# A change to a kernel

A Trainium2 kernel in Tile for eight cores. Each change is traced through the code before it is run; then its result is given, and at the end why.

## The inputs

From the reference program:

~~~python
kernel_name = 'mk_hybrid_d1_jaxref_r4_f88e99'
~~~

The reference program's inputs, by name, type and shape, before any split over the cores:

~~~text
L0_attn_a_x: bfloat16 [8, 1024, 256]
L0_attn_a_ln_w: bfloat16 [256]
L0_attn_a_ln_b: bfloat16 [256]
L0_attn_a_Wq: bfloat16 [256, 256]
L0_attn_a_Wk: bfloat16 [256, 256]
L0_attn_a_Wv: bfloat16 [256, 512]
L0_attn_a_Wg: bfloat16 [256, 512]
L0_attn_a_g_norm_w: bfloat16 [128]
L0_attn_a_Wo: bfloat16 [512, 256]
L0_attn_b_wq: bfloat16 [256, 256]
L0_attn_b_bq: bfloat16 [256]
L0_attn_b_wk: bfloat16 [256, 256]
L0_attn_b_bk: bfloat16 [256]
L0_attn_b_wv: bfloat16 [256, 256]
L0_attn_b_bv: bfloat16 [256]
L0_attn_b_wo: bfloat16 [256, 256]
L0_attn_b_bo: bfloat16 [256]
L0_attn_b_rel_bias: bfloat16 [32, 16]
L0_ffn_W_r: bfloat16 [256, 256]
L0_ffn_W_k: bfloat16 [256, 256]
L0_ffn_W_v: bfloat16 [256, 256]
L0_ffn_mu_r: bfloat16 [256]
L0_ffn_mu_k: bfloat16 [256]
~~~

## The kernel

This version passes the check below. Lines that stand in the diff are not repeated here, as marked.

~~~python
import math
import ml_dtypes
import numpy as np
import concourse.bass as bass
from concourse import mybir
from concourse.libnrt import PhysicalAddress
from concourse.replica_groups import (
    get_dma_mask_from_physical,
    logical_to_physical_core_id,
)
BF = mybir.dt.bfloat16
F32 = mybir.dt.float32
ACT = mybir.ActivationFunctionType
ALU = mybir.AluOpType
EPS = 1e-5
T, D, NB = 1024, 256, 8
bf16 = ml_dtypes.bfloat16
def input_shard_spec():
    return {"L0_attn_a_x": (("core_a", "core_b", "hbm"), None, None)}
def _tables():
    p = np.arange(128)
    t = np.arange(T)
    d = p % 64
    inv = 1.0 / 10000.0 ** (np.arange(0, 64, 2, dtype=np.float64) / 64)
    ang = t[None, :] * inv[d % 32][:, None]
    sign = np.where(d < 32, -1.0, 1.0)[:, None]
    cos, sin = np.cos(ang), np.sin(ang) * sign
    cs = np.zeros((128, NB, 2, 4, 128))
    for s in range(4):
        pair = s % 2
        h = 2 * pair + p // 64
        g = np.log(1.0 - 2.0 ** (-5.0 - h))[:, None] * (t[None, :] + 1)
        w = np.exp(g) * 64**-0.5 if s < 2 else np.exp(-g)
        cs[:, :, 0, s, :] = (cos * w).reshape(128, NB, 128)
        cs[:, :, 1, s, :] = (sin * w).reshape(128, NB, 128)
    ident = np.eye(128)
    flip = np.eye(128)[::-1]
    causal = (p[None, :] >= p[:, None]).astype(np.float64)
    same = (p[:, None] // 32 == p[None, :] // 32).astype(np.float64)
    pick = same * (p[:, None] % 32 < 16) * (p[None, :] % 32 == 16)
    ones = np.ones((128, 1))
    n = np.arange(384) - 127
    bucket = np.where(
        n < 16,
        np.maximum(n, 0),
        np.minimum(
            31,
            16
            + (
                np.log(np.maximum(n, 1).astype(np.float32) / np.float32(16))
                / np.float32(np.log(128 / 16))
                * np.float32(16)
            ).astype(np.int32),
        ),
    )
    oneh = np.zeros((128, 384 + 128))
    oneh[bucket, np.arange(384)] += 1.0
# ... lines 58 to 64 stand in the diff
    v, g, a, pe, sp = nc.vector, nc.gpsimd, nc.scalar, nc.tensor, nc.sync
    out = outs[0]
    cs_np, const_np = _tables()
    cs_d = nc.inline_tensor(cs_np.reshape(128, -1), name="rope_tab")
    const_d = nc.inline_tensor(const_np, name="const_tab")
    NC_ = const_np.shape[1]
    kc_d = nc.dram_tensor("standin_scratch", [4, 128], BF)
    toep_d = nc.dram_tensor("toep_scratch", [16, 384], BF)
    groups = [list(range(8))]
    with (
        tc.sbuf_pool(name="const", bufs=1) as cp,
        tc.sbuf_pool(name="state", bufs=1) as st,
        tc.sbuf_pool(name="ovl", bufs=1) as ov,
        tc.sbuf_pool(name="work", bufs=3) as wk,
        tc.sbuf_pool(name="probs", bufs=4) as pr,
        tc.psum_pool(name="psc", bufs=2) as psc,
        tc.psum_pool(name="pacc", bufs=1) as pacc,
        tc.psum_pool(name="pscr", bufs=3) as pscr,
    ):
        x_all = st.tile([128, NB, D], BF, name="x_all")
        x_in = ins["L0_attn_a_x"][0].rearrange("(n p) d -> p n d", p=128)
# ... lines 86 to 138 stand in the diff
        oneh0 = const[:, 1024:1152]
# ... lines 140 to 162 stand in the diff
            for kt in range(2):
                for dt_ in range(2):
                    pe.transpose(ps[:, kt * 2 + dt_, :], r_[:, dt_, kt * 128:kt * 128 + 128], ident)
            return ps
        def wplain(nm, scale=None):
            ps = wtrans(nm, nm)
            t_ = cp.tile([128, 2, 256], BF, name="T" + nm)
            src = ps[:].rearrange("p (k d) e -> p k (d e)", k=2)
            if scale is None:
                v.tensor_copy(t_[:], src)
            else:
                v.tensor_scalar(t_[:], src, scale, None, ALU.mult)
            return t_
# ... lines 176 to 188 stand in the diff
                    pe.matmul(ps[:, gi:gi + 1], lhsT=sqw[:, kt, gi * 128:gi * 128 + 128], rhs=onec, start=(kt == 0), stop=(kt == 1))
            bsq = wk.tile([128, 4], F32, name="bsq", bufs=1)
            v.tensor_tensor(bsq[:], bqk[:, 4:8], bqk[:, 4:8], ALU.mult)
            nsq = wk.tile([128, 4], BF, name="nsq", bufs=1)
# ... lines 193 to 198 stand in the diff
            g.tensor_tensor(kr_[:], ks[:], phalf[:], ALU.pow)
            kb_ = wk.tile([128, 4], BF, name="krmsb", bufs=1)
            v.tensor_scalar(kb_[:], kr_[:], -2.3 / 3.19, None, ALU.mult)
# ... lines 202 to 207 stand in the diff
            v.tensor_copy(krow[:], pst[:])
            sp.dma_start(kc_d[:], krow[:])
            kbc = wk.tile([128, 16], BF, name="kbc", bufs=1)
# ... lines 211 to 218 stand in the diff
            ta = cp.tile([128, 2, 256], BF, name="A" + nm)
            tb_ = cp.tile([128, 2, 256], BF, name="B" + nm)
# ... lines 221 to 227 stand in the diff
        phalf = cp.tile([128, 4], F32, name="phalf")
        v.memset(phalf[:], 0.5)
        Wc = cp.tile([128, 4, 128], BF, name="Wc")
        onerow = cp.tile([128, 4], BF, name="onerow")
        pickrow = const[:, 1153:1154]
        v.tensor_copy(onerow[:], pickrow.to_broadcast([128, 4]))
        ET = cp.tile([128, 16, 2, 128], BF, name="ET")
        e0 = cp.tile([128, 16], BF, name="e0")
        def setup_bias():
            psv = pscr.tile([16, 384], F32, name="ps_vec", tag="ps")
            pe.matmul(psv[:], lhsT=relb[:], rhs=oneh, start=True, stop=True)
            vec = wk.tile([16, 384], BF, name="vec", bufs=1)
            a.activation(vec[:], psv[:], ACT.Exp)
            sp.dma_start(toep_d[:], vec[:])
            rev = ov.tile([128, 16, 256], BF, name="rev", offset=8192)
            td = toep_d[:]
            sp.dma_start(rev[:], bass.AP(tensor=td.tensor, offset=0, ap=[[1, 128], [384, 16], [1, 256]]))
            for i in range(8):
# ... lines 246 to 255 stand in the diff
        KT = st.tile([128, 4, T], BF, name="KT")
        Qc = st.tile([128, 4, T], BF, name="Qc")
        Qr = [st.tile([128, 16, 128], BF, name=f"Qr{i}") for i in range(2)]
        for i, t_ in enumerate(Qr):
            (v if i % 2 else g).memset(t_[:].rearrange("p h t -> p (h t)").bitcast(F32), 0.0)
        accS = st.tile([128, NB, 272], F32, name="accS")
        Vp = st.tile([128, NB, 16, 17], BF, name="Vp")
        Vf = st.tile([128, NB, 16, 17], BF, name="Vf")
        S32 = st.tile([128, 2, 128], F32, name="S32")
        Sb = st.tile([128, 2, 128], BF, name="Sb")
        qm = [st.tile([128, 2, 2, 128], BF, name=f"qm{i}") for i in range(2)]
        for t_ in qm:
            g.memset(t_[:], 0.0)
        g.memset(Vp[:, :, :, 16:17], 1.0)
        yout = st.tile([128, NB, D], BF, name="yout")
        def ln_stats(src, n):
            st6 = wk.tile([128, 6], F32, name="st6")
            mv = wk.tile([128, 2], F32, name="mv")
            v.bn_stats(st6[:], src)
            v.bn_aggr(mv[:], st6[:])
            return mv
        def rstd_of(mv):
            ve = wk.tile([128, 1], F32, name="ve")
            r_ = wk.tile([128, 1], F32, name="rr")
            v.tensor_scalar(ve[:], mv[:, 1:2], EPS, None, ALU.add)
            g.tensor_tensor(r_[:], ve[:], nhalf[:, 0:1], ALU.pow)
            return r_
        def norm_T(src, tag):
            mv = ln_stats(src, tag)
            r_ = rstd_of(mv)
            xn = wk.tile([128, 256], BF, name="xn")
            v.tensor_scalar(xn[:], src, mv[:, 0:1], r_[:, 0:1], ALU.subtract, ALU.mult)
            ps = pscr.tile([128, 2, 128], BF, name="ps_nT", tag="ps")
# ... lines 289 to 296 stand in the diff
            v.tensor_scalar(ve[:, 0:1], mv[:, 1:2], EPS, None, ALU.add)
            v.tensor_scalar(ve[:, 1:2], mv[:, 1:2], 1.0 + EPS, EPS * EPS, ALU.mult, ALU.add)
# ... lines 299 to 315 stand in the diff
                psq = pscr.tile([128, 4, 128], F32, name="ps_q", tag="ps")[:]
                psr = pscr.tile([128, 4, 128], F32, name="ps_r", tag="ps")[:]
            for ps, w0, w1 in ((psq, wq, wk_), (psr, wqr, wkr)):
                for s in range(4):
# ... lines 320 to 336 stand in the diff
                psv = pscr.tile([128, 512], F32, name="ps_v", tag="ps")[:]
                psg = pscr.tile([128, 512], F32, name="ps_g", tag="ps")[:]
            for kt in range(2):
                pe.matmul(psv, lhsT=nT[:, kt, :], rhs=wv[:, kt, :], start=(kt == 0), stop=(kt == 1))
            vb = wk.tile([128, 512], BF, name="vb")
            a.copy(vb[:], psv)
            for kt in range(2):
                pe.matmul(psg, lhsT=nT[:, kt, :], rhs=wg[:, kt, :], start=(kt == 0), stop=(kt == 1))
            tg = wk.tile([128, 512], BF, name="tg")
            a.activation(tg[:], psg, ACT.Tanh, scale=0.5)
            sg = tg
            v.scalar_tensor_tensor(sg[:], tg[:], 1.0, psg, ALU.add, ALU.mult)
            yield
            psa = pscr.tile([128, 4, 128], F32, name="ps_a", tag="ps")
            for pair in range(2):
                pe.matmul(psa[:, 2 * pair:2 * pair + 2, :].rearrange("p a b -> p (a b)"), lhsT=kT[:, pair, :], rhs=qmt[:, pair].rearrange("p a b -> p (a b)"), start=True, stop=True)
            am = wk.tile([128, 4, 128], BF, name="am")
            v.tensor_tensor(am[:], psa[:], causal.unsqueeze(1).to_broadcast([128, 4, 128]), ALU.mult)
            pso = pscr.tile([128, 4, 128], F32, name="ps_o", tag="ps")
            for h_ in range(4):
                pe.matmul(pso[:, h_, :], lhsT=am[:, h_, :], rhs=vb[:, h_ * 128:h_ * 128 + 128], start=True, stop=(n == 0))
                if n > 0:
                    pe.matmul(pso[:, h_, :], lhsT=qmt[:, h_ // 2, h_ % 2, :], rhs=Sb[:, h_ // 2, :], start=False, stop=True)
            yield
            if n < NB - 1:
                psk = pscr.tile([128, 2, 128], BF, name="ps_k", tag="ps")
                for pair in range(2):
                    pe.transpose(psk[:, pair, :], kT[:, pair, :], ident)
                kt_ = wk.tile([128, 2, 128], BF, name="ktok")
                v.tensor_copy(kt_[:], psk[:])
                psm = pscr.tile([128, 2, 128], F32, name="ps_m", tag="ps")
                for h_ in range(4):
                    o_ = 64 * (h_ % 2)
                    pe.matmul(psm[o_:o_ + 64, h_ // 2, :], lhsT=kt_[:, h_ // 2, o_:o_ + 64], rhs=vb[:, h_ * 128:h_ * 128 + 128], start=True, stop=True)
                if n == 0:
                    v.tensor_copy(S32[:], psm[:])
                else:
                    v.tensor_tensor(S32[:], psm[:], S32[:], ALU.add)
                a.copy(Sb[:], S32[:])
            yield
            ss = wk.tile([128, 4], F32, name="ss")
            sq = wk.tile([128, 512], BF, name="sq", bufs=1)
            for h_ in range(4):
                a.activation(sq[:, h_ * 128:h_ * 128 + 128], pso[:, h_, :], ACT.Square, scale=128.0**-0.5, accum_out=ss[:, h_:h_ + 1])
            sse = wk.tile([128, 4], F32, name="sse")
            ro = wk.tile([128, 4], F32, name="ro")
            v.tensor_scalar(sse[:], ss[:], EPS, None, ALU.add)
            g.tensor_tensor(ro[:], sse[:], nhalf[:], ALU.pow)
            og = wk.tile([128, 4, 128], BF, name="og")
            v.tensor_tensor(og[:].rearrange("p a b -> p (a b)"), pso[:].rearrange("p a b -> p (a b)"), sg[:], ALU.mult)
            ogn = og
            g.tensor_tensor(ogn[:], og[:], ro[:].unsqueeze(2).to_broadcast([128, 4, 128]), ALU.mult)
            yield
            pst = pscr.tile([128, 4, 128], BF, name="ps_ot", tag="ps")
# ... lines 391 to 403 stand in the diff
            ps = norm_T(xin, "f")
            xT = xlT[which]
            v.tensor_copy(xT[:, :, 1 + n * 128:129 + n * 128], ps[:])
            yield
# ... lines 408 to 421 stand in the diff
            kr = wk.tile([128, 2, 128], BF, name="kr")
            k2 = kr
            a.activation(kr[:], psk[:], ACT.Relu)
            v.tensor_tensor(k2[:], kr[:], kr[:], ALU.mult)
# ... lines 426 to 432 stand in the diff
            yield
        def qkv(n, x2):
            ps = norm_T(x2[:], "b")
            xT = wk.tile([128, 2, 128], BF, name="xbT")
            v.tensor_copy(xT[:], ps[:])
            yield
# ... lines 439 to 448 stand in the diff
            a.activation(qa[:], psq[:], ACT.Relu)
            for s in range(4):
                pe.matmul(psq[:, s, :], lhsT=Wc[:, s, :], rhs=qa[:, s, :], start=False, stop=(s == 3), skip_group_check=True)
            v.tensor_tensor(Qc[:, :, tok], psq[:], bqk[:, 0:4].unsqueeze(2).to_broadcast([128, 4, 128]), ALU.add)
# ... lines 453 to 459 stand in the diff
        def load_q(n):
            t_ = Qr[nq[0] % len(Qr)]
            nq[0] += 1
            tv = t_[:].rearrange("p (g r) t -> p g r t", r=4)
            for r in range(4):
                rs_ = slice(32 * r, 32 * r + 32)
                sp.dma_start(tv[rs_, :, r, :], Qc[rs_, :, n * 128:n * 128 + 128])
            return t_
        def wave(J):
            return [(q, [J] if q < 2 * J else list(range(J + 1))) for q in range(2 * J + 2)]
        def group(J, n, kps):
            qt = load_q(n)
            todo = [(kp, hg) for kp in kps for hg in range(4)]
            acc = pacc.tile([128, 512], F32, name="acc")
            held = None
            def pv(kp, hg, p, first, last):
                for i in range(4):
                    h_ = 4 * hg + i
                    for k in range(2):
                        kb = 2 * kp + k
                        vv = Vf if kb > n else Vp
                        pe.matmul(acc[:, h_ * 17:h_ * 17 + 17], lhsT=p[:, i, k, :], rhs=vv[:, kb, h_, :], start=(first and i == 0 and k == 0), stop=(last and i == 3 and k == 1), skip_group_check=True)
            for idx, (kp, hg) in enumerate(todo):
                s = psc.tile([128, 4, 2, 128], F32, name="s")
                for i in range(4):
                    for k in range(2):
                        kb = 2 * kp + k
                        pe.matmul(s[:, i, k, :], lhsT=KT[:, hg, kb * 128:kb * 128 + 128], rhs=qt[:, 4 * hg + i, :], start=True, stop=True, skip_group_check=True)
                p = pr.tile([128, 4, 2, 128], BF, name="p")
                a.activation(p[:].rearrange("p a b c -> p (a b c)"), s[:].rearrange("p a b c -> p (a b c)"), ACT.Exp, scale=0.25)
                hs = slice(4 * hg, 4 * hg + 4)
                if kp == n // 2 and n % 2 == 1:
                    v.tensor_tensor(p[:], p[:], ET[:, hs], ALU.mult)
                elif kp == n // 2:
                    v.tensor_tensor(p[:, :, 0, :], p[:, :, 0, :], ET[:, hs, 1, :], ALU.mult)
                elif n % 2 == 0 and kp == n // 2 - 1:
                    v.tensor_tensor(p[:, :, 1, :], p[:, :, 1, :], ET[:, hs, 0, :], ALU.mult)
                if held is not None:
                    pv(*held, False)
                held = (kp, hg, p, idx == 0)
                yield
            pv(*held, True)
            if n // 2 == J:
                v.tensor_copy(accS[:, n], acc[:, 0:272])
            else:
                v.tensor_tensor(accS[:, n], acc[:, 0:272], accS[:, n], ALU.add)
        def attn_out(n, box):
            av = accS[:, n].rearrange("p (h e) -> p h e", e=17)
            rl = wk.tile([128, 16], F32, name="rl")
            v.reciprocal(rl[:], av[:, :, 16])
            an = wk.tile([128, 16, 16], BF, name="an")
            v.tensor_tensor(an[:], av[:, :, 0:16], rl[:].unsqueeze(2).to_broadcast([128, 16, 16]), ALU.mult)
            ps = pscr.tile([128, 2, 128], BF, name="ps_aT", tag="ps")
            anf = an[:].rearrange("p h e -> p (h e)")
            for kt in range(2):
                pe.transpose(ps[:, kt, :], anf[:, kt * 128:kt * 128 + 128], ident)
            yield
            aT = wk.tile([128, 2, 128], BF, name="aT")
# ... lines 518 to 549 stand in the diff
                for f in list(live):
# ... lines 551 to 556 stand in the diff
        def tail(n):
            box = []
            yield from attn_out(n, box)
            yield from ffn(n, box[0][:], 1, yout[:, n, :])
        def together(main, back, per):
            due = 0.0
            for _ in main:
                due += per
                while due >= 1.0:
                    due -= 1.0
# ... lines 567 to 577 stand in the diff
        with tc.collective(replica_groups=groups, shared_outs=[recv[:]], sems=NB // PIECE) as cc:
            def send(n):
                n0 = n - PIECE + 1
                sp.dma_start(out_v[0, :, n0:n + 1], yout[:, n0:n + 1, :])
                sem = cc.sems[n // PIECE]
                for arm in tc.SwitchCoreId([mybir.EngineType.Pool, mybir.EngineType.SP], n=128):
                    rank = arm.logical % 8
                    if rank == 0:
                        total = 0
                        for r in range(1, 8):
                            src_phys = logical_to_physical_core_id(arm.logical + r, arm.node_id_4)
                            total += bin(get_dma_mask_from_physical(src_phys, arm.pa.phys)).count("1")
                        cc.wait_entry_barrier(synchronizes=[recv[:]])
                        cc.wait_inc(sem, total, acquire=[recv[:, :, n0:n + 1, :]])
                        for r in range(1, 8):
                            sp.dma_start(out_v[r, :, n0:n + 1], recv[:, r, n0:n + 1, :])
                    else:
                        dst_phys = logical_to_physical_core_id(arm.logical - rank, arm.node_id_4)
                        pa = PhysicalAddress.from_phys(dst_phys)
                        cc.remote_dma(recv[:, rank, n0:n + 1, :], yout[:, n0:n + 1, :], remote_sem=sem, pid=pa.pnc, routing_id=pa.rid, dma_engine_mask=get_dma_mask_from_physical(arm.pa.phys, dst_phys))
            def ending(n):
                yield from tail(n)
                if n % PIECE == PIECE - 1:
                    send(n)
            back = iter(())
            for q, kps in wave(3):
                together(group(3, q, kps), back, 2.0 if len(kps) == 1 else 0.6)
                back = ending(q)
            for _ in back:
                pass
~~~

## The check

Each version is built for the chip and then run in the instruction-level simulator with its race detector on. The run must end, and the outputs must be finite and agree with the reference within bounds. A version can fail by a data race, a semaphore race, a deadlock, NaN or inf, wrong values, a read of memory that it has not written, or a refusal by the build. The simulator fills memory that was never written with NaN and refuses most reads of bytes that still belong to an earlier tile. Tile gives a tile its slot at its first write; tiles of one tag take their slots in the order in which the code first writes them, while other ready work may be reordered; a deadlock over slots is found when the kernel is built.

## Change 1, to the kernel above

~~~diff
--- before.py
+++ after.py
@@ -58,7 +58,7 @@
     oneh[31, :384] -= 1.0
     oneh[0, 384:] += 1.0
     oneh[31, 384:] -= 1.0
-    const = np.concatenate([ident, flip, causal, same, pick, oneh, ones, (p % 32 == 16).astype(np.float64)[:, None]], axis=1)
+    const = np.concatenate([ident, causal, flip, same, pick, oneh, ones, (p % 32 == 16).astype(np.float64)[:, None]], axis=1)
     return cs.astype(bf16), const.astype(bf16)
 def kernel(tc, ins, outs):
     nc = tc.nc
@@ -86,53 +86,56 @@
         const = cp.tile([128, NC_], BF, name="const")
         cs = ov.tile([128, NB, 2, 4, 128], BF, name="cs", offset=16384)
         cs_src = cs_d[:].rearrange("p (n c s t) -> p n c s t", n=NB, c=2, s=4)
-        def wload(eng, name, kt, n, off=None):
+        def wload(name, kt, n, off=None):
             if off is None:
                 t_ = cp.tile([128, kt, n], BF, name=name)
             else:
                 t_ = ov.tile([128, kt, n], BF, name=name, offset=off)
-            eng.dma_start(t_[:], ins[name].rearrange("(k p) n -> p k n", p=128))
+            sp.dma_start(t_[:], ins[name].rearrange("(k p) n -> p k n", p=128))
             return t_
+        vrow = ov.tile([16, 128], BF, name="vrow", offset=7168)
+        brow = ov.tile([8, 4, 32], BF, name="brow", offset=7424)
+        g.memset(brow[:], 0.0)
+        relb = cp.tile([128, 16], BF, name="relb")
+        g.memset(relb[:], 0.0)
         sp.dma_start(x_all[:, 0:2], x_in[:, 0:2])
-        a.dma_start(const[:], const_d[:])
-        wq = wload(sp, "L0_attn_a_Wq", 2, 256)
-        wk_ = wload(a, "L0_attn_a_Wk", 2, 256)
+        sp.dma_start(const[:, 0:256], const_d[:, 0:256])
+        wq = wload("L0_attn_a_Wq", 2, 256)
+        wk_ = wload("L0_attn_a_Wk", 2, 256)
+        vecs = [("L0_attn_a_ln_w", 2), ("L0_attn_a_ln_b", 2), ("L0_ffn_mu_r", 2), ("L0_ffn_mu_k", 2), ("L0_attn_a_g_norm_w", 1)]
+        row = 0
+        for nm, k in vecs:
+            sp.dma_start(vrow[row:row + k, :], ins[nm].rearrange("(k p) -> k p", p=128))
+            row += k
         sp.dma_start(cs[:, 0], cs_src[:, 0])
-        lnw = cp.tile([128, 2], BF, name="lnw")
-        lnb = cp.tile([128, 2], BF, name="lnb")
-        gnw = cp.tile([128, 1], BF, name="gnw")
-        a.dma_start(lnw[:], ins["L0_attn_a_ln_w"].rearrange("(k p) -> p k", p=128))
-        a.dma_start(lnb[:], ins["L0_attn_a_ln_b"].rearrange("(k p) -> p k", p=128))
-        wv = wload(sp, "L0_attn_a_Wv", 2, 512)
-        wg = wload(a, "L0_attn_a_Wg", 2, 512)
+        wv = wload("L0_attn_a_Wv", 2, 512)
+        wg = wload("L0_attn_a_Wg", 2, 512)
+        sp.dma_start(cs[:, 1], cs_src[:, 1])
+        raw = {}
+        def rload(i, nm):
+            raw[nm] = wload(nm, 2, 256, off=1024 * i)
+        rload(0, "L0_ffn_W_r")
+        rload(1, "L0_ffn_W_k")
+        rload(2, "L0_ffn_W_v")
+        wo_r = wload("L0_attn_a_Wo", 4, 256)
+        rload(3, "L0_attn_b_wk")
+        rload(4, "L0_attn_b_wq")
+        for i, nm in enumerate(["L0_attn_b_bq", "L0_attn_b_bk"]):
+            sp.dma_start(brow[4 * i:4 * i + 4, :, 0:16], ins[nm].rearrange("(g r i) -> g r i", g=4, r=4))
+        sp.dma_start(const[:, 256:NC_], const_d[:, 256:NC_])
+        sp.dma_start(relb[0:32, :], ins["L0_attn_b_rel_bias"][:, :])
         sp.dma_start(x_all[:, 2:8], x_in[:, 2:8])
-        a.dma_start(gnw[:], ins["L0_attn_a_g_norm_w"].rearrange("(k p) -> p k", p=128))
-        wo_r = wload(sp, "L0_attn_a_Wo", 4, 256)
-        raw = {}
-        for i, nm in enumerate(["L0_ffn_W_r", "L0_ffn_W_k", "L0_ffn_W_v", "L0_attn_b_wq", "L0_attn_b_wk", "L0_attn_b_wv", "L0_attn_b_wo"]):
-            raw[nm] = wload(sp if i % 2 else a, nm, 2, 256, off=1024 * i)
-        mur = cp.tile([128, 2], BF, name="mur")
-        muk = cp.tile([128, 2], BF, name="muk")
-        a.dma_start(mur[:], ins["L0_ffn_mu_r"].rearrange("(k p) -> p k", p=128))
-        a.dma_start(muk[:], ins["L0_ffn_mu_k"].rearrange("(k p) -> p k", p=128))
-        bqk = cp.tile([128, 8], BF, name="bqk")
-        g.memset(bqk[:], 0.0)
-        for i, nm in enumerate(["L0_attn_b_bq", "L0_attn_b_bk"]):
-            bsrc = ins[nm].rearrange("(g r i) -> r i g", g=4, r=4)
-            for r in range(4):
-                (sp if i else a).dma_start(bqk[32 * r:32 * r + 16, 4 * i:4 * i + 4], bsrc[r])
+        sp.dma_start(cs[:, 2:4], cs_src[:, 2:4])
+        rload(5, "L0_attn_b_wv")
         bvb = cp.tile([128, 256], BF, name="bvb")
         bob = cp.tile([128, 256], BF, name="bob")
         sp.dma_start(bvb[:], ins["L0_attn_b_bv"][:].partition_broadcast(128))
-        a.dma_start(bob[:], ins["L0_attn_b_bo"][:].partition_broadcast(128))
-        relb = cp.tile([128, 16], BF, name="relb")
-        g.memset(relb[:], 0.0)
-        sp.dma_start(relb[0:32, :], ins["L0_attn_b_rel_bias"][:, :])
-        for n in range(1, NB):
-            (sp if n % 2 else a).dma_start(cs[:, n], cs_src[:, n])
+        sp.dma_start(bob[:], ins["L0_attn_b_bo"][:].partition_broadcast(128))
+        rload(6, "L0_attn_b_wo")
+        sp.dma_start(cs[:, 4:8], cs_src[:, 4:8])
         ident = const[:, 0:128]
-        flip = const[:, 128:256]
-        causal = const[:, 256:384]
+        causal = const[:, 128:256]
+        flip = const[:, 256:384]
         same = const[:, 384:512]
         pick = const[:, 512:640]
         oneh = const[:, 640:1024]
@@ -140,23 +143,27 @@
         onec = const[:, 1152:1153]
         wqr = cp.tile([128, 2, 256], BF, name="wqr")
         wkr = cp.tile([128, 2, 256], BF, name="wkr")
-        for src, dst in ((wq, wqr), (wk_, wkr)):
+        for src, dst, cp_ in ((wq, wqr, a.copy), (wk_, wkr, g.tensor_copy)):
             sv = src[:].rearrange("p k (h e) -> p (k h) e", e=64)
             dv = dst[:].rearrange("p k (h e) -> p (k h) e", e=64)
-            g.tensor_copy(dv[:, :, 0:32], sv[:, :, 32:64])
-            g.tensor_copy(dv[:, :, 32:64], sv[:, :, 0:32])
-        lnwf = cp.tile([128, 2], F32, name="lnwf")
-        lnbf = cp.tile([128, 2], F32, name="lnbf")
-        v.tensor_copy(lnwf[:], lnw[:])
-        v.tensor_copy(lnbf[:], lnb[:])
-        gnwf = cp.tile([128, 1], F32, name="gnwf")
-        v.tensor_scalar(gnwf[:], gnw[:], 0.5, None, ALU.mult)
+            cp_(dv[:, :, 0:32], sv[:, :, 32:64])
+            cp_(dv[:, :, 32:64], sv[:, :, 0:32])
+        psw = pscr.tile([128, 16], BF, name="ps_vecs", tag="ps")
+        pe.transpose(psw[:, 0:9], vrow[0:9, :], ident[0:9, 0:9])
+        vf = cp.tile([128, 16], F32, name="vf")
+        v.tensor_copy(vf[:, 0:9], psw[:, 0:9])
+        lnwf, lnbf, gnwf = vf[:, 0:2], vf[:, 2:4], vf[:, 8:9]
+        muf = vf[:, 4:8]
+        nmuf = vf[:, 9:13]
         wo_s = wo_r
-        v.tensor_scalar(wo_s[:], wo_r[:], gnwf[:, 0:1], None, ALU.mult)
-        muf = cp.tile([128, 8], F32, name="muf")
-        v.tensor_copy(muf[:, 0:2], mur[:])
-        v.tensor_copy(muf[:, 2:4], muk[:])
-        v.tensor_scalar(muf[:, 4:8], muf[:, 0:4], -1.0, 1.0, ALU.mult, ALU.add)
+        bqk = cp.tile([128, 8], BF, name="bqk")
+        def setup_scales():
+            v.tensor_scalar(nmuf, muf, -1.0, 1.0, ALU.mult, ALU.add)
+            v.tensor_scalar(wo_s[:], wo_r[:], gnwf, 0.5, ALU.mult, ALU.mult)
+        def setup_bqk():
+            ps = pscr.tile([128, 8], BF, name="ps_bqk", tag="ps")
+            pe.transpose(ps[:], brow[:].rearrange("g r i -> g (r i)"), ident[0:8, 0:8])
+            v.tensor_copy(bqk[:], ps[:])
         def wtrans(nm, key):
             ps = pscr.tile([128, 4, 128], BF, name="ps_tr", tag="ps")
             r_ = raw[nm]
@@ -176,13 +183,13 @@
         def wslot(nm):
             ps = wtrans(nm, nm)
             t_ = cp.tile([128, 2, 16, 32], BF, name="S" + nm)
-            g.memset(t_[:], 0.0)
+            v.memset(t_[:].rearrange("p k h e -> p (k h e)").bitcast(F32), 0.0)
             v.tensor_copy(t_[:, :, :, 0:16], ps[:].rearrange("p (k d) (h e) -> p k (d h) e", k=2, e=16))
             return t_
         def setup_standin():
             sqw = wk.tile([128, 2, 512], BF, name="sqw", bufs=1)
-            wf = bwk[:].rearrange("p k h e -> p k (h e)")
-            g.tensor_tensor(sqw[:], wf, wf, ALU.mult)
+            wf = W["bk"][:].rearrange("p k h e -> p k (h e)")
+            a.activation(sqw[:], wf, ACT.Square)
             ps = pscr.tile([128, 4], F32, name="ps_kn", tag="ps")
             for gi in range(4):
                 for kt in range(2):
@@ -193,6 +200,7 @@
             v.tensor_tensor(nsq[:], ps[:], bsq[:], ALU.add)
             ps2 = pscr.tile([128, 4], F32, name="ps_kn2", tag="ps")
             pe.matmul(ps2[:], lhsT=same, rhs=nsq[:], start=True, stop=True)
+            yield
             ks = wk.tile([128, 4], F32, name="ks", bufs=1)
             v.tensor_copy(ks[:], ps2[:])
             kr_ = wk.tile([128, 4], F32, name="krms", bufs=1)
@@ -202,6 +210,7 @@
             v.tensor_tensor(Wc[:], pick.unsqueeze(1).to_broadcast([128, 4, 128]), kb_[:].unsqueeze(2).to_broadcast([128, 4, 128]), ALU.mult)
             kcol = wk.tile([128, 4], BF, name="kcol", bufs=1)
             v.tensor_scalar(kcol[:], kr_[:], 1.15 / 3.19, None, ALU.mult)
+            yield
             pst = pscr.tile([4, 128], BF, name="ps_kc", tag="ps")
             pe.transpose(pst[:], kcol[:], ident)
             krow = wk.tile([4, 128], BF, name="krow", bufs=1)
@@ -211,8 +220,8 @@
             kcv = kc_d[:].rearrange("g (r i) -> (g r) i", i=32)[:, 0]
             sp.dma_start(kbc[:], kcv.partition_broadcast(128))
             wsum = wk.tile([128, 2, 16], F32, name="wsum", bufs=1)
-            v.tensor_reduce(wsum[:], bwq[:, :, :, 0:16], axis=mybir.AxisListType.X, op=ALU.add)
-            v.tensor_tensor(bwq[:, :, :, 16], wsum[:], kbc[:].unsqueeze(1).to_broadcast([128, 2, 16]), ALU.mult)
+            v.tensor_reduce(wsum[:], W["bq"][:, :, :, 0:16], axis=mybir.AxisListType.X, op=ALU.add)
+            v.tensor_tensor(W["bq"][:, :, :, 16], wsum[:], kbc[:].unsqueeze(1).to_broadcast([128, 2, 16]), ALU.mult)
             v.tensor_tensor(bqk[:, 4:8], bqk[:, 4:8], onerow[:], ALU.add)
         def wshift(nm, m):
             ps = wtrans(nm, nm)
@@ -221,7 +230,7 @@
             src = ps[:].rearrange("p (k d) e -> p k (d e)", k=2)
             for kt in range(2):
                 v.tensor_scalar(ta[:, kt], src[:, kt], muf[:, m * 2 + kt:m * 2 + kt + 1], None, ALU.mult)
-                v.tensor_scalar(tb_[:, kt], src[:, kt], muf[:, 4 + m * 2 + kt:5 + m * 2 + kt], None, ALU.mult)
+                v.tensor_scalar(tb_[:, kt], src[:, kt], nmuf[:, m * 2 + kt:m * 2 + kt + 1], None, ALU.mult)
             return ta, tb_
         nhalf = cp.tile([128, 4], F32, name="nhalf")
         v.memset(nhalf[:], -0.5)
@@ -246,10 +255,12 @@
                 psf = pscr.tile([128, 2, 2, 128], F32, name="ps_flip", tag="ps")
                 pe.matmul(psf[:].rearrange("p a b c -> p (a b c)"), lhsT=flip, rhs=rev[:, 2 * i:2 * i + 2, :].rearrange("p a b -> p (a b)"), start=True, stop=True)
                 for j in range(2):
-                    v.tensor_copy(ET[:, 2 * i:2 * i + 2, j, :], psf[:, :, 1 - j, :])
+                    (a.copy if j else v.tensor_copy)(ET[:, 2 * i:2 * i + 2, j, :], psf[:, :, 1 - j, :])
+                yield
             ps0 = pscr.tile([128, 16], F32, name="ps_e0", tag="ps")
             pe.matmul(ps0[:], lhsT=oneh0, rhs=relb[:], start=True, stop=True)
             a.activation(e0[:], ps0[:], ACT.Exp)
+            yield
         xlT = [st.tile([128, 2, 1 + T], BF, name=f"xlT{i}") for i in range(2)]
         for t_ in xlT:
             g.memset(t_[:, :, 0:1], 0.0)
@@ -289,8 +300,11 @@
             for kt in range(2):
                 pe.transpose(ps[:, kt, :], xn[:, kt * 128:kt * 128 + 128], ident)
             return ps
+        x2b = st.tile([128, NB, D], F32, name="x2b")
+        shift = st.tile([128, NB], F32, name="shift")
         def retention(n, box):
             xt = x_all[:, n, :]
+            early = n < 4
             mv = ln_stats(xt, "a")
             ve = wk.tile([128, 2], F32, name="ve2")
             rr = wk.tile([128, 2], F32, name="rr2")
@@ -299,17 +313,17 @@
             g.tensor_tensor(rr[:], ve[:], nhalf[:, 0:2], ALU.pow)
             nn = wk.tile([128, 256], BF, name="nn")
             v.tensor_scalar(nn[:], xt, mv[:, 0:1], rr[:, 1:2], ALU.subtract, ALU.mult)
-            h = wk.tile([128, 256], F32, name="h", bufs=2)
-            g.tensor_scalar(h[:], xt, mv[:, 0:1], rr[:, 0:1], ALU.subtract, ALU.mult)
-            g.tensor_tensor(h[:], h[:], xt, ALU.add)
             psn = pscr.tile([128, 2, 128], BF, name="ps_nn", tag="ps")
             for kt in range(2):
                 pe.transpose(psn[:, kt, :], nn[:, kt * 128:kt * 128 + 128], ident)
+            r1 = wk.tile([128, 1], F32, name="r1")
+            v.tensor_scalar(r1[:], rr[:, 0:1], 1.0, None, ALU.add)
+            v.tensor_tensor(shift[:, n:n + 1], mv[:, 0:1], rr[:, 0:1], ALU.mult)
             nT = wk.tile([128, 2, 128], BF, name="nT")
             for kt in range(2):
                 a.activation(nT[:, kt, :], psn[:, kt, :], ACT.Identity, bias=lnbf[:, kt:kt + 1], scale=lnwf[:, kt:kt + 1])
             yield
-            if n < 4:
+            if early:
                 psqr = psc.tile([128, 2, 4, 128], F32, name="ps_q", tag="s")
                 psq, psr = psqr[:, 0], psqr[:, 1]
             else:
@@ -320,17 +334,21 @@
                     w = w0 if s < 2 else w1
                     for kt in range(2):
                         pe.matmul(ps[:, s, :], lhsT=w[:, kt, (s % 2) * 128:(s % 2) * 128 + 128], rhs=nT[:, kt, :], start=(kt == 0), stop=(kt == 1))
-            rc = wk.tile([128, 4, 128], BF, name="rc")
-            rs = wk.tile([128, 4, 128], BF, name="rs")
-            v.tensor_tensor(rc[:], psq, cs[:, n, 0], ALU.mult)
-            v.tensor_tensor(rs[:], psr, cs[:, n, 1], ALU.mult)
+            rcs = wk.tile([128, 2, 4, 128], BF, name="rcs", bufs=2)
+            rc, rs = rcs[:, 0], rcs[:, 1]
+            if early:
+                a.copy(rcs[:].rearrange("p a b c -> p (a b c)"), psqr[:].rearrange("p a b c -> p (a b c)"))
+                v.tensor_tensor(rcs[:], rcs[:], cs[:, n], ALU.mult)
+            else:
+                v.tensor_tensor(rc[:], psq, cs[:, n, 0], ALU.mult)
+                v.tensor_tensor(rs[:], psr, cs[:, n, 1], ALU.mult)
             kT = wk.tile([128, 2, 128], BF, name="kT")
             v.tensor_tensor(kT[:], rc[:, 2:4], rs[:, 2:4], ALU.add)
             qmt = qm[n % 2]
             v.tensor_tensor(qmt[0:64, :, 0, :], rc[0:64, 0:2], rs[0:64, 0:2], ALU.add)
             v.tensor_tensor(qmt[64:128, :, 1, :], rc[64:128, 0:2], rs[64:128, 0:2], ALU.add)
             yield
-            if n < 4:
+            if early:
                 psvg = psc.tile([128, 2, 512], F32, name="ps_vg", tag="s")
                 psv, psg = psvg[:, 0], psvg[:, 1]
             else:
@@ -391,13 +409,13 @@
             for h_ in range(4):
                 pe.transpose(pst[:, h_, :], ogn[:, h_, :], ident)
             oT = wk.tile([128, 4, 128], BF, name="oT")
-            v.tensor_copy(oT[:], pst[:])
+            (a.copy if early else v.tensor_copy)(oT[:], pst[:])
             yield
             psy = pscr.tile([128, 256], F32, name="ps_y", tag="ps")
             for h_ in range(4):
                 pe.matmul(psy[:], lhsT=oT[:, h_, :], rhs=wo_s[:, h_, :], start=(h_ == 0), stop=(h_ == 3))
-            x1 = wk.tile([128, 256], F32, name="x1", bufs=2)
-            v.tensor_tensor(x1[:], psy[:], h[:], ALU.add)
+            x1 = wk.tile([128, 256], F32, name="x1", bufs=4)
+            v.scalar_tensor_tensor(x1[:], xt, r1[:, 0:1], psy[:], ALU.mult, ALU.add)
             box.append(x1)
             yield
         def ffn(n, xin, which, dst):
@@ -408,14 +426,14 @@
             cur = [xT[:, kt, 1 + n * 128:129 + n * 128] for kt in range(2)]
             prv = [xT[:, kt, n * 128:128 + n * 128] for kt in range(2)]
             psr = pscr.tile([128, 256], F32, name="ps_r", tag="ps")
-            seq = [(cur[0], wra, 0), (cur[1], wra, 1), (prv[0], wrb, 0), (prv[1], wrb, 1)]
+            seq = [(cur[0], W["ra"], 0), (cur[1], W["ra"], 1), (prv[0], W["rb"], 0), (prv[1], W["rb"], 1)]
             for i, (l, w, kt) in enumerate(seq):
                 pe.matmul(psr[:], lhsT=l, rhs=w[:, kt, :], start=(i == 0), stop=(i == 3))
             yield
             tr = wk.tile([128, 256], BF, name="tr")
             a.activation(tr[:], psr[:], ACT.Tanh, scale=0.5)
             psk = pscr.tile([128, 2, 128], F32, name="ps_fk", tag="ps")
-            seq = [(cur[0], wka, 0), (cur[1], wka, 1), (prv[0], wkb, 0), (prv[1], wkb, 1)]
+            seq = [(cur[0], W["ka"], 0), (cur[1], W["ka"], 1), (prv[0], W["kb"], 0), (prv[1], W["kb"], 1)]
             for dt_ in range(2):
                 for i, (l, w, kt) in enumerate(seq):
                     pe.matmul(psk[:, dt_, :], lhsT=w[:, kt, dt_ * 128:dt_ * 128 + 128], rhs=l, start=(i == 0), stop=(i == 3))
@@ -426,7 +444,7 @@
             yield
             psv = pscr.tile([128, 256], F32, name="ps_fv", tag="ps")
             for dt_ in range(2):
-                pe.matmul(psv[:], lhsT=k2[:, dt_, :], rhs=wvt[:, dt_, :], start=(dt_ == 0), stop=(dt_ == 1))
+                pe.matmul(psv[:], lhsT=k2[:, dt_, :], rhs=W["vt"][:, dt_, :], start=(dt_ == 0), stop=(dt_ == 1))
             y = wk.tile([128, 256], F32, name="y", bufs=2)
             v.scalar_tensor_tensor(y[:], tr[:], 1.0, psv[:], ALU.add, ALU.mult)
             g.tensor_tensor(dst, y[:], xin, ALU.add)
@@ -439,10 +457,10 @@
             tok = slice(n * 128, n * 128 + 128)
             psk = pscr.tile([128, 4, 128], F32, name="ps_bk", tag="ps")
             psq = pscr.tile([128, 4, 128], F32, name="ps_bq", tag="ps")
-            for ps_, w in ((psq, bwq), (psk, bwk)):
+            for ps_, w in ((psq, W["bq"]), (psk, W["bk"])):
                 for s in range(4):
                     for kt in range(2):
-                        pe.matmul(ps_[:, s, :], lhsT=w[:, kt, s * 4:s * 4 + 4, :].rearrange("p h e -> p (h e)"), rhs=xT[:, kt, :], start=(s == 0 and kt == 0), stop=(w is bwk and s == 3 and kt == 1), skip_group_check=True)
+                        pe.matmul(ps_[:, s, :], lhsT=w[:, kt, s * 4:s * 4 + 4, :].rearrange("p h e -> p (h e)"), rhs=xT[:, kt, :], start=(s == 0 and kt == 0), stop=(w is W["bk"] and s == 3 and kt == 1), skip_group_check=True)
             v.tensor_tensor(KT[:, :, tok], psk[:], bqk[:, 4:8].unsqueeze(2).to_broadcast([128, 4, 128]), ALU.add)
             yield
             qa = wk.tile([128, 4, 128], BF, name="qa")
@@ -453,7 +471,7 @@
             yield
             psv = pscr.tile([128, 256], F32, name="ps_bv", tag="ps")
             for kt in range(2):
-                pe.matmul(psv[:], lhsT=xT[:, kt, :], rhs=bwv[:, kt, :], start=(kt == 0), stop=(kt == 1))
+                pe.matmul(psv[:], lhsT=xT[:, kt, :], rhs=W["bv"][:, kt, :], start=(kt == 0), stop=(kt == 1))
             v.tensor_tensor(Vp[:, n, :, 0:16], psv[:].rearrange("p (h e) -> p h e", e=16), bvb[:].rearrange("p (h e) -> p h e", e=16), ALU.add)
             g.tensor_tensor(Vf[:, n], Vp[:, n], e0[:].unsqueeze(2).to_broadcast([128, 16, 17]), ALU.mult)
         nq = [0]
@@ -518,32 +536,45 @@
             v.tensor_copy(aT[:], ps[:])
             psy = pscr.tile([128, 256], F32, name="ps_ay", tag="ps")
             for kt in range(2):
-                pe.matmul(psy[:], lhsT=aT[:, kt, :], rhs=bwo[:, kt, :], start=(kt == 0), stop=(kt == 1))
+                pe.matmul(psy[:], lhsT=aT[:, kt, :], rhs=W["bo"][:, kt, :], start=(kt == 0), stop=(kt == 1))
             x3 = wk.tile([128, 256], F32, name="x3", bufs=2)
             v.tensor_tensor(x3[:], psy[:], x2b[:, n, :], ALU.add)
             box.append(x3)
             yield
-        x2b = st.tile([128, NB, D], F32, name="x2b")
-        wra, wrb = wshift("L0_ffn_W_r", 0)
-        wka, wkb = wshift("L0_ffn_W_k", 1)
-        wvt = wplain("L0_ffn_W_v", 0.5)
-        bwq = wslot("L0_attn_b_wq")
-        bwk = wslot("L0_attn_b_wk")
-        setup_standin()
-        bwv = wplain("L0_attn_b_wv")
-        bwo = wplain("L0_attn_b_wo")
-        setup_bias()
-        def front(n):
+        W = {}
+        def prepare():
+            setup_scales()
+            yield
+            W["ra"], W["rb"] = wshift("L0_ffn_W_r", 0)
+            yield
+            W["ka"], W["kb"] = wshift("L0_ffn_W_k", 1)
+            yield
+            W["vt"] = wplain("L0_ffn_W_v", 0.5)
+            yield
+            W["bq"] = wslot("L0_attn_b_wq")
+            yield
+            W["bk"] = wslot("L0_attn_b_wk")
+            setup_bqk()
+            yield
+            yield from setup_standin()
+            W["bv"] = wplain("L0_attn_b_wv")
+            yield
+            W["bo"] = wplain("L0_attn_b_wo")
+            yield
+            yield from setup_bias()
+        x1s = {}
+        def layer1(n):
             box = []
             yield from retention(n, box)
+            x1s[n] = box[0]
+        def layer2(n):
             x2 = wk.tile([128, 256], F32, name="x2", bufs=2)
-            yield from ffn(n, box[0][:], 0, x2[:])
-            g.tensor_tensor(x2b[:, n, :], x2[:], bob[:], ALU.add)
+            yield from ffn(n, x1s[n][:], 0, x2[:])
+            g.scalar_tensor_tensor(x2b[:, n, :], x2[:], shift[:, n:n + 1], bob[:], ALU.subtract, ALU.add)
             yield from qkv(n, x2)
-        def pair(J):
-            x_, y_ = front(2 * J), front(2 * J + 1)
-            for _ in range(5):
-                next(x_)
+        def lockstep(x_, y_, lag):
+            for _ in range(lag):
+                next(x_, None)
                 yield
             live = [x_, y_]
             while live:
@@ -551,6 +582,17 @@
                     if next(f, live) is live:
                         live.remove(f)
                     yield
+        def alternate(*streams):
+            live = list(streams)
+            while live:
+                for f in list(live):
+                    if next(f, live) is live:
+                        live.remove(f)
+                    yield
+        def first(J):
+            return lockstep(layer1(2 * J), layer1(2 * J + 1), 2)
+        def second(J):
+            return lockstep(layer2(2 * J), layer2(2 * J + 1), 1)
         def attention(J):
             for q, kps in wave(J):
                 yield from group(J, q, kps)
@@ -567,11 +609,14 @@
                     next(back, None)
             for _ in back:
                 pass
-        for _ in pair(0):
+        for _ in alternate(first(0), prepare()):
+            pass
+        for _ in alternate(second(0), first(1)):
             pass
         for J in range(3):
             chunks = sum(4 * len(k) for _, k in wave(J))
-            together(attention(J), pair(J + 1), 36.0 / chunks)
+            back = alternate(second(J + 1), first(J + 2)) if J < 2 else second(J + 1)
+            together(attention(J), back, (45.0 if J < 2 else 22.0) / chunks)
         recv = ov.tile([128, 8, NB, D], BF, name="recv", offset=0)
         PIECE = 2
         out_v = out.rearrange("b (n p) d -> b p n d", p=128)
~~~

### Trace

1. The diff in order.
 - The const columns swap `causal` and `flip`.
 - `wload` loses its engine argument. All loads go to `sp`, and `const` and `cs` are loaded in pieces.
 - New `vrow` (ov 7168) and `brow` (ov 7424) replace the `lnw`, `lnb`, `gnw`, `mur`, `muk` and `bqk` loads.
 - The `wqr` copies move to ACT; the `wkr` copies stay on Pool. `vf` comes from a transpose, and `setup_scales` and `setup_bqk` are new.
 - `wslot` memsets on `v`. `setup_standin` and `setup_bias` become generators, and half of the `ET` copies go to ACT.
 - `retention` drops `h`. It gains `r1`, `shift` and `rcs` (bufs=2), an ACT copy for n < 4, and `x1` with bufs=4.
 - Weights live in dict `W`. `front` and `pair` become `layer1`, `layer2`, `lockstep`, `alternate`, `first` and `second`.

2. Do the const columns agree with the slices? The order ident 0, causal 128, flip 256, same 384, pick 512, oneh 640..1152, ones 1152, row mask 1153 gives `NC_` = 1154. The new `causal = const[:, 128:256]` and `flip = const[:, 256:384]` match. The DMAs cover 0:256 and 256:1154, so every column is written.

3. Do the overlays collide? Each raw tile is 2*256*2 = 1024 B, so seven end at 7168. `vrow` takes 7168..7424, `brow` 4*32*2 = 256 B to 7680, `rev` starts at 8192, `cs` runs 16384..32768. They are disjoint. `recv` (8*8*256*2 = 32768 B) covers all of them, but it is first written in the ending, after the last `cs` read in `first(3)`.

4. Vectors. Rows go in as ln_w 0-1, ln_b 2-3, mu_r 4-5, mu_k 6-7, g_norm 8: nine rows, and `vrow[0:9, :]` reads exactly those. The result is `psw[:, 0:9]`, with `vf` slices 0:2, 2:4, 4:8 and 8:9 as named. Does an odd count of nine bf16 outputs hurt? The Trainium skill's PSUM page says that a PE transpose of 2-byte elements pairs a last slot with zero, so column 9 becomes 0 and nobody reads it. `nmuf` is `vf[:, 9:13]`, in SBUF, written by `setup_scales` before `wshift` reads it. For m=1, kt=1 the index is 3: mu_k's second half in `muf`, its complement in `nmuf`. The gate factor 0.5 moved into `wo_s` as `gnwf, 0.5, ALU.mult, ALU.mult`.

5. `bqk`. `brow` row 4*i+g, column 32*r+e; the transpose puts partition 32r+e, column 4i+g, which equals the removed DMA layout. Columns 16:32 of each r come from `g.memset(brow[:], 0.0)`. `setup_bqk` precedes `setup_standin`, the first reader.

6. Is dropping the constant part of `h` right? Old h = (x-m)r + x = x(1+r) - m*r. New `x1` = x*r1 + psy, too high by `shift` = m*r, one value per token. `norm_T` subtracts the row mean, so both the ffn norm and the qkv norm ignore it; variance is unchanged. The residual carries it to `x2`, and `x2b` is computed as x2 - `shift` + `bob`. The last use thus sees the right value. `g.scalar_tensor_tensor` has its operands in SBUF (`x2`, `shift`, `bob`), so Pool touches no PSUM. `v.scalar_tensor_tensor` for `x1` has one PSUM tensor, `psy`.

7. First writes under new names. `prepare` is exhausted with `first(0)` before `second(0)`, so `W`, `e0`, `ET` and `bqk` exist before ffn, qkv and attention. `wo_s` is scaled in prepare's first step, after xS1 but before S8 reads it. `x1s[n]` is set when `layer1` ends, and each `first` ends before the matching `second` starts: `together` drains `back`.

8. State order with lag 2. Number retention segments S1..S8. `lockstep` gives xS1, xS2, xS3, yS1, xS4, yS2, xS5, yS3, xS6, yS4. `Sb` is written in xS5 and read for n+1 in yS4, later in order. `qm[n % 2]` differs for x and y. In layer2 with lag 1, y's read of the previous block's `xlT` column follows x's first segment.

9. Slots of tag `ps` (3 banks). Held across yields: `pso` S4..S6, ffn `psr` one step, qkv `psq` one step, `ps_kn2` one step, `ps_aT` one step.
 With first(0) and prepare: pso + `ps_kn2` + one temporary = 3.
 With J=0, second(1) beside first(2), step 6 is tight. After xF4, y's `psr` (F2) still awaits tanh in step 7, x's `pso` is held, and yS2 for n=5 takes `ps_q` and `ps_r`: four tiles. Is that a deadlock? The tanh that frees `psr` depends only on written matmuls and a `tr` slot (three, at most two live). Likewise `v.tensor_tensor(rc[:], psq, ...)` depends only on `ps_q`, `cs` and `rcs`, and not on `ps_r`. Both are ready without the fourth tile's write, and ready work may be reordered past a blocked first write. So a slot comes free.
 Q2 needs `psq` and `psk` beside one `pso`: three.

10. Tag `s`: n < 4 uses two-bank tiles, each read out in its own segment, and no attention runs then. `x1`: n=2,3 waiting plus n=4,5 being written = 4 slots. `r1` has at most two live of three. `rcs` is consumed in its segment.

11. PSUM collision in `ET`: ACT and DVE both read `psf`, one 2 KiB bank. The Trainium skill's PSUM page says that simultaneous reads by two engines collide. They are reads of one tile, and Tile serializes two engines on a bank within a tensor, so they are ordered.

12. Space: `rc` plus `rs` at 6144 B become `rcs` at 4096 B, `h` frees 2048 B and `x1` adds 2048 B; growth elsewhere is small. The early ACT copy adds one bf16 rounding before the `cs` multiply, comparable to roundings already there.

13. Weighing: the riskiest new access is the fourth `ps` tile in step 9, closed by `a.activation(tr[:], psr[:], ACT.Tanh, scale=0.5)` and the `rc` multiply, which can run first. Next is Pool's `scalar_tensor_tensor`, whose operands are in legal memory. The forecast is a pass, with a residue of doubt on slots and builder checks.

Verdict before the run: it passes the check (chance of passing: 79 in 100).

### Result

The version was refused by the build.

~~~text
ValueError: I-764: Engine Pool is invalid for TensorScalarPtr instruction. Must be DVE. A scalar_tensor_tensor runs only on the Vector engine (DVE), and the compiler refuses the program. Use nc.vector.scalar_tensor_tensor
~~~

## Trying a fix

The message says that a `scalar_tensor_tensor` given to Pool is an invalid TensorScalarPtr instruction and must run on DVE. The only such call is in `layer2`: `g.scalar_tensor_tensor(x2b[:, n, :], x2[:], shift[:, n:n + 1], bob[:], ALU.subtract, ALU.add)`. The change set it off when it replaced the legal Pool add of `x2` and `bob` by this fused operation, which also removes `shift`. Steps 6 and 13 checked only whether the operands lie in memory that Pool can reach, not whether Pool has the instruction. The repair tried here still forms x2 - `shift` + `bob`, on a permitted engine. Changing `g` to `v` does this with one instruction and no temporary, whereas splitting it on Pool would add one. The other printed `scalar_tensor_tensor` calls already use `v`.

~~~diff
--- before.py
+++ after.py
@@ -571,5 +571,5 @@
             x2 = wk.tile([128, 256], F32, name="x2", bufs=2)
             yield from ffn(n, x1s[n][:], 0, x2[:])
-            g.scalar_tensor_tensor(x2b[:, n, :], x2[:], shift[:, n:n + 1], bob[:], ALU.subtract, ALU.add)
+            v.scalar_tensor_tensor(x2b[:, n, :], x2[:], shift[:, n:n + 1], bob[:], ALU.subtract, ALU.add)
             yield from qkv(n, x2)
         def lockstep(x_, y_, lag):
~~~

The patched call has the engine that the message demands, the same operands and the same arithmetic. All its operands are in SBUF and start at partition 0, and Tile orders it after the Pool write of `x2`. It adds no tile and no byte. The remaining risk is a fault that the refusal hid, above all the three banks of tag `ps` when `second` and `first` alternate, or the total of SBUF. These look sound, so a pass is expected. Chance of passing: 82 in 100.

The patched version passed the check.

The pass confirms that the Vector-engine call builds and that the whole patched version meets the check; it was not run on a chip. The patch cures the fault for the check. It gives up Pool as the engine for this residual step. One remark in the try is false: "splitting it on Pool would add one". A second instruction would be needed, but no temporary, since `x2b[:, n, :]` could hold the intermediate.

## Why change 1 failed

The deciding rule comes from the message: a `scalar_tensor_tensor` is accepted on the Vector engine only, wherever its operands lie. Before the change Pool did only `g.tensor_tensor(x2b[:, n, :], x2[:], bob[:], ALU.add)` here, a form that the build accepts, and `h` already held the mean term, so no third operand had to be folded in.

On a chip. The build refuses this version, so no program exists and nothing reaches a chip.

The trace in hindsight. Step 6 went wrong. It named the deciding call and closed it with "so Pool touches no PSUM", and step 13 repeated that its operands are "in legal memory". Memory was tested; whether Pool has the instruction at all was assumed.

In the printed code every `scalar_tensor_tensor` call that stood before the change, such as the one writing `sg` and the one writing `y`, is on `v`, while the Pool calls are `memset`, `tensor_copy`, `tensor_tensor` and a `tensor_scalar`. The new call was thus the first printed one of its kind on that engine, which marked it for a check.

The algebra in step 6 is right. Step 9 concerns a possible slot deadlock; the patched version keeps those lines and passed the check, so that suspicion did not come true there. Step 12's `rcs` total also holds: 2 buffers of 2048 B make 4096 B, against 6144 B for `rc` and `rs` at 3 buffers of 1024 B each.

To carry over. When a change puts a fused operation on Pool, check that Pool accepts that instruction as well as that its operands lie in SBUF; a scalar_tensor_tensor is accepted on the Vector engine only.
